# PSUM placement of the carry-key transpose and of the violation sums in the edge-count build of a GNN and mixture-of-experts kernel

A Trainium2 kernel in raw Bass, reviewed for correctness before it was run.

## The reference

~~~python
import numpy as np
import jax
import jax.numpy as jnp
def _softmax(x, axis=-1):
    return jax.nn.softmax(x, axis=axis)
def _gelu(x):
    return jax.nn.gelu(x, approximate=True)
def _silu(x):
    return jax.nn.silu(x)
def _sigmoid(x):
    return jax.nn.sigmoid(x)
def _layernorm(x, axis=-1, eps=1e-05):
    m = jnp.mean(x, axis=axis, keepdims=True)
    v = jnp.var(x, axis=axis, keepdims=True)
    return (x - m) / jnp.sqrt(v + eps)
def _scatter_add(tgt, idx, src, axis=0):
    return tgt.at[idx].add(src)
def _segment_sum(src, seg, n):
    return jax.ops.segment_sum(src, seg, n)
kernel_name = 'mk_gnn_ffn_d1_gnn_r8_61dbb5'
def setup_inputs(seed: int=0):
    np.random.seed(seed)
    _w = jnp.asarray
    def _rec_inputs():
        import jax
        import jax.numpy as jnp
        _gk = jax.random.key(seed)
        x = -0.0002117 + 1 * jax.random.normal(jax.random.fold_in(_gk, 1), (1250, 512), jnp.float32)
        _s = jax.random.randint(jax.random.fold_in(_gk, 2), (20000,), 0, 1250, jnp.int32)
        _d = jax.random.randint(jax.random.fold_in(_gk, 3), (20000,), 0, 1250, jnp.int32)
        _loop = jnp.arange(1250, dtype=jnp.int32)
        src = jnp.concatenate([_s, _d, _loop])
        dst = jnp.concatenate([_d, _s, _loop])
        _o = jnp.argsort(dst, stable=True)
        src = src[_o]
        dst = dst[_o]
        return (x, src, dst)
    x, src, dst = _rec_inputs()
    def _L0_gnn_setup():
        import jax, jax.numpy as jnp
        import numpy as np
        N = 6250
        E = 200000
        IN_DIM, HID, LAT = (512, 128, 64)
        DEC_DIMS = [128, 256]
        OUT_DIM = 512
        def _glorot(key, shape):
            fan_in, fan_out = (shape[1], shape[0])
            lim = (6.0 / (fan_in + fan_out)) ** 0.5
            return jax.random.uniform(key, shape, jnp.float32, -lim, lim)
        def gcn_conv(x, W, b, src, dst, n):
            h = x @ W.T
            loop = jnp.arange(n, dtype=src.dtype)
            s = jnp.concatenate([src, loop])
            d = jnp.concatenate([dst, loop])
            deg = jnp.zeros((n,), h.dtype).at[d].add(1.0)
            dinv = jnp.where(deg > 0, deg ** (-0.5), 0.0)
            norm = dinv[s] * dinv[d]
            msg = h[s] * norm[:, None]
            out = jax.ops.segment_sum(msg, d, num_segments=n)
            return out + b
        key = jax.random.key(seed)
        ks = jax.random.split(key, 12)
        x = jax.random.normal(ks[0], (N, IN_DIM), jnp.float32)
        edge_index = jax.random.randint(ks[1], (2, E), 0, N, jnp.int64)
        W1 = _glorot(ks[2], (HID, IN_DIM))
        b1 = jnp.zeros((HID,), jnp.float32)
        W2 = _glorot(ks[3], (LAT, HID))
        b2 = jnp.zeros((LAT,), jnp.float32)
        Wd1 = _glorot(ks[4], (DEC_DIMS[0], LAT))
        bd1 = jnp.zeros((DEC_DIMS[0],), jnp.float32)
        Wd2 = _glorot(ks[5], (DEC_DIMS[1], DEC_DIMS[0]))
        bd2 = jnp.zeros((DEC_DIMS[1],), jnp.float32)
        Wd3 = _glorot(ks[6], (OUT_DIM, DEC_DIMS[1]))
        bd3 = jnp.zeros((OUT_DIM,), jnp.float32)
        return dict(x=x, edge_index=edge_index, W1=W1, b1=b1, W2=W2, b2=b2, Wd1=Wd1, bd1=bd1, Wd2=Wd2, bd2=bd2, Wd3=Wd3, bd3=bd3)
    _L0_gnn_all = _L0_gnn_setup()
    _L0_gnn_in = {k: v for k, v in _L0_gnn_all.items() if k in ('W1', 'b1', 'W2', 'b2', 'Wd1', 'bd1', 'Wd2', 'bd2', 'Wd3', 'bd3')}
    del _L0_gnn_all
    def _L0_ffn_setup():
        import jax, jax.numpy as jnp
        import numpy as np
        NUM_EXPERTS = 8
        TOP_K = 2
        key = jax.random.key(seed)
        k0, k1, k2, k3, k4 = jax.random.split(key, 5)
        sl, bs, hs, ffn = (256, 2, 512, 256)
        T = sl * bs
        x = jax.random.normal(k0, (sl, bs, hs), jnp.float32)
        expert_weights = jax.random.uniform(k1, (T, TOP_K), jnp.float32)
        expert_indices = jax.random.randint(k2, (T, TOP_K), 0, NUM_EXPERTS)
        w1 = jax.random.normal(k3, (NUM_EXPERTS, hs, ffn), jnp.float32) * hs ** (-0.5)
        w2 = jax.random.normal(k4, (NUM_EXPERTS, ffn, hs), jnp.float32) * ffn ** (-0.5)
        return dict(x=x, expert_weights=expert_weights, expert_indices=expert_indices, w1=w1, w2=w2)
    _L0_ffn_all = _L0_ffn_setup()
    _L0_ffn_in = {k: v for k, v in _L0_ffn_all.items() if k in ('expert_weights', 'expert_indices', 'w1', 'w2')}
    del _L0_ffn_all
    return {'x': x, 'src': src, 'dst': dst, 'L0_gnn_W1': _L0_gnn_in['W1'], 'L0_gnn_b1': _L0_gnn_in['b1'], 'L0_gnn_W2': _L0_gnn_in['W2'], 'L0_gnn_b2': _L0_gnn_in['b2'], 'L0_gnn_Wd1': _L0_gnn_in['Wd1'], 'L0_gnn_bd1': _L0_gnn_in['bd1'], 'L0_gnn_Wd2': _L0_gnn_in['Wd2'], 'L0_gnn_bd2': _L0_gnn_in['bd2'], 'L0_gnn_Wd3': _L0_gnn_in['Wd3'], 'L0_gnn_bd3': _L0_gnn_in['bd3'], 'L0_ffn_expert_weights': _L0_ffn_in['expert_weights'], 'L0_ffn_expert_indices': _L0_ffn_in['expert_indices'], 'L0_ffn_w1': _L0_ffn_in['w1'], 'L0_ffn_w2': _L0_ffn_in['w2']}
def reference(x, src, dst, L0_gnn_W1, L0_gnn_b1, L0_gnn_W2, L0_gnn_b2, L0_gnn_Wd1, L0_gnn_bd1, L0_gnn_Wd2, L0_gnn_bd2, L0_gnn_Wd3, L0_gnn_bd3, L0_ffn_expert_weights, L0_ffn_expert_indices, L0_ffn_w1, L0_ffn_w2):
    import jax
    import jax.numpy as jnp
    def _L0_gnn_ref(x, edge_index, W1, b1, W2, b2, Wd1, bd1, Wd2, bd2, Wd3, bd3):
        import jax, jax.numpy as jnp
        import numpy as np
        N = 6250
        E = 200000
        IN_DIM, HID, LAT = (512, 128, 64)
        DEC_DIMS = [128, 256]
        OUT_DIM = 512
        def _glorot(key, shape):
            fan_in, fan_out = (shape[1], shape[0])
            lim = (6.0 / (fan_in + fan_out)) ** 0.5
            return jax.random.uniform(key, shape, jnp.float32, -lim, lim)
        def gcn_conv(x, W, b, src, dst, n):
            h = x @ W.T
            loop = jnp.arange(n, dtype=src.dtype)
            s = jnp.concatenate([src, loop])
            d = jnp.concatenate([dst, loop])
            deg = jnp.zeros((n,), h.dtype).at[d].add(1.0)
            dinv = jnp.where(deg > 0, deg ** (-0.5), 0.0)
            norm = dinv[s] * dinv[d]
            msg = h[s] * norm[:, None]
            out = jax.ops.segment_sum(msg, d, num_segments=n)
            return out + b
        src, dst = (edge_index[0], edge_index[1])
        n = x.shape[0]
        h = gcn_conv(x, W1, b1, src, dst, n)
        h = jax.nn.relu(h)
        z = gcn_conv(h, W2, b2, src, dst, n)
        y = jax.nn.relu(z @ Wd1.T + bd1)
        y = jax.nn.relu(y @ Wd2.T + bd2)
        return y @ Wd3.T + bd3
    def _L0_ffn_ref(x, expert_weights, expert_indices, w1, w2):
        import jax, jax.numpy as jnp
        import numpy as np
        NUM_EXPERTS = 8
        TOP_K = 2
        in_shape = x.shape
        hs = in_shape[-1]
        x_flat = x.reshape(-1, hs)
        T = x_flat.shape[0]
        flat_ids = expert_indices.reshape(-1)
        order = jnp.argsort(flat_ids)
        bin_ids = flat_ids[order]
        token_ids = order // TOP_K
        xg = x_flat[token_ids]
        y = jnp.zeros_like(xg)
        for e in range(NUM_EXPERTS):
            h = jax.nn.gelu(xg @ w1[e], approximate=False)
            y = jnp.where((bin_ids == e)[:, None], h @ w2[e], y)
        w = expert_weights.reshape(-1)[order][:, None]
        out = jnp.zeros((T, hs), x.dtype).at[token_ids].add(w * y)
        return out.reshape(in_shape)
    edge_index = jnp.stack([src, dst])
    x = x + _L0_gnn_ref(_layernorm(x, axis=-1), edge_index, L0_gnn_W1, L0_gnn_b1, L0_gnn_W2, L0_gnn_b2, L0_gnn_Wd1, L0_gnn_bd1, L0_gnn_Wd2, L0_gnn_bd2, L0_gnn_Wd3, L0_gnn_bd3)
    x = x + _L0_ffn_ref(_layernorm(x, axis=-1)[None], L0_ffn_expert_weights, L0_ffn_expert_indices, L0_ffn_w1, L0_ffn_w2)[0]
    return x
_drawn_inputs = setup_inputs
def setup_inputs(seed=0):
    import zlib
    import numpy as np
    out = dict(_drawn_inputs(seed))
    spreads = {'L0_gnn_b1': (0.0, 0.612),
     'L0_gnn_b2': (0.0, 0.31),
     'L0_gnn_bd1': (0.0, 0.269),
     'L0_gnn_bd2': (0.0, 0.1),
     'L0_gnn_bd3': (0.0, 0.1)}
    factors = {'L0_gnn_W1': 5.068}
    for name, (base, spread) in spreads.items():
        noise = np.random.default_rng([zlib.crc32(name.encode()), seed]).standard_normal(out[name].shape)
        drawn = base * np.exp(spread * noise) if base else spread * noise
        out[name] = jnp.asarray(drawn.astype(out[name].dtype))
    for name, factor in factors.items():
        out[name] = (out[name] * factor).astype(out[name].dtype)
    return out
~~~

## The kernel before

This version failed with a data race:

~~~text
PsumBankConflict: PSUM bank conflict (core 0): Activation READ(bank2) and the earlier PE WRITE(bank2) both use PSUM bank 2, partitions 0-31, and nothing orders them: the earlier instruction is PE instruction #25 and engine Activation is only synchronized with PE instructions through #20. Two engines may not access one 2048-byte PSUM bank within the same 32-partition quadrant at the same time, reads included and whether or not their bytes overlap (here partitions 0-127 on PE and 0-127 on Activation): the bank is one single-ported RAM per partition and the hardware does not arbitrate. On trn2 the NEFF runs to completion and NRT reports TRAINIUM_NC_ERROR_TYPE_PSUM_COLLISION (NRT_EXEC_COMPLETED_WITH_ERR, code 1004), a colliding read can return corrupted data and a colliding Activation or DVE write is mostly dropped; measured for every pairing of a PE write, an Activation read or write and a DVE read or write in one block, clean across quadrants and across banks. Order the two with a semaphore wait, or put them on different banks. (neuron-cc's scheduler fences such pairs, in a pass concourse does not run; Tile serializes the accesses to each PSUM bank.)
Prior Instruction I-1970 :  PE Matmult wait:S[s_carry_row]>=1 out=[dt.float32@bank2_set+324:[[512, 128], [1, 40]]] in=[dt.bfloat16@ident_bf_set+1:[[128, 81], [2, 40]], dt.bfloat16@at2_set+4096:[[12800, 81], [1, 128]]] start_tensor_calc=True stop_tensor_calc=True tile_size=(128, 128) tile_position=(0, 0)  update:S[s_carryT]++1
[cut]
~~~

Parts that the change does not touch are left out, as marked.

~~~python
from contextlib import ExitStack
import concourse.bass as bass
from concourse import mybir
ALU = mybir.AluOpType
ACT = mybir.ActivationFunctionType
AX = mybir.AxisListType
F32 = mybir.dt.float32
BF16 = mybir.dt.bfloat16
FP16 = mybir.dt.float16
F32R = mybir.dt.float32r
I32 = mybir.dt.int32
P = 128
EPS = 1e-5
def ceil_div(a, b):
    return -(-a // b)
def gnn_moe(nc, x, src, dst, W1T, b1, W2T, b2, Wd1T, bd1, Wd2T, bd2, Wd3T, bd3, gate_w, gate_i,
            w1, w2, out):
    N, D = x.shape
    E = src.shape[0]
    HID, LAT = W1T.shape[1], W2T.shape[1]
    DEC1, DEC2 = Wd1T.shape[1], Wd2T.shape[1]
    T, TOPK = gate_w.shape
    NE, _, FF = w1.shape
    KD, KF = D // P, FF // P
    CH = ceil_div(N, P)
    TAIL = N - (CH - 1) * P
    NP = CH * P
    TC = T // P
    WINDOW = 8
    COLS = CH * WINDOW
    BATCH = 8
    ROWT = 4
    ROWS = ceil_div(E, ROWT * P)
    TILES = ROWS * ROWT
    NBATCH = ceil_div(TILES, BATCH)
    WIDE = 40
    WIDE_LAST = 48
    NPW = NP + 24
    SLOTS = 160
    MORE = SLOTS - P
    J = TC * TOPK
    RING = 4
    BUILD_BANKS = 4
    NWIN = ceil_div(NP, WINDOW)
    FULL = E // (ROWT * P)
    LEFT = E - FULL * ROWT * P
    NO_SOURCE = 8191
    FULL_BATCHES = NBATCH - 1
    LAST_TILES = TILES - FULL_BATCHES * BATCH
    FIRSTS = ceil_div(E, P)
    assert CH * WIDE_LAST <= 512 and T % P == 0 and ROWS <= P and N + WIDE_LAST <= NPW and NWIN * WINDOW == NP
    assert RING == BUILD_BANKS and LEFT > 0 and ROWS == FULL + 1 and BATCH == 2 * ROWT and LAST_TILES == ROWT
    HEAD = 32
    TRANSPOSED = [1 + 3 * c for c in range(CH)]
    PROJECTED = [3 + 3 * c for c in range(CH)]
    CENTRED = 2
    assert (NBATCH - 1 - HEAD) % BUILD_BANKS == 0 and HEAD % BUILD_BANKS == 0 and HEAD > PROJECTED[-1]
    SPANS = [(a, min(512, NP - a)) for a in range(0, NP, 512)]
    CHUNKS = [(a // P, (a + n) // P) for a, n in SPANS]
    assert len(SPANS) == 3 and SPANS[0][1] == T
    ctx = ExitStack()
    with ctx:
        def sb(name, shape, dt=F32):
            return ctx.enter_context(nc.sbuf_tensor(name, shape, dt))
        def sb2(name, shape, dt, second):
            with nc.sbuf_tensor(name, shape, dt) as first:
# ... lines 67 to 69 left out
        def sem(name):
            return ctx.enter_context(nc.semaphore(name))
        bank = [ctx.enter_context(nc.psum_tensor(f"bank{i}", [P, 512], F32)) for i in range(8)]
# ... lines 73 to 102 left out
        W_HI = 3
# ... lines 104 to 109 left out
        RING_LEN = max(RING * BATCH * (P + COLS), 5 * NP + J * SLOTS)
# ... lines 111 to 119 left out
        H_RAW = 3
# ... lines 121 to 123 left out
        TP = NBATCH * BATCH
# ... lines 125 to 134 left out
        NV = 3 * ROWT + 2
        viol = sb("viol", [ROWS, NV])
        NZ = FULL_BATCHES + 3
# ... lines 138 to 149 left out
        SWEPT = 4
        sweep = xn[:, :, :].rearrange("p a n -> p (a n)").bitcast(BF16).rearrange("p (i n) -> p i n", i=SWEPT)
        XG = 3
# ... lines 153 to 196 left out
        x2_rows = nc.dram_tensor("x2_rows", [T, D], F32).ap()
        y_rows = nc.dram_tensor("y_rows", [NE * SLOTS, D], F32).ap()
# ... lines 199 to 324 left out
        NEARLY = 6
        NCONST = 9
        SOON = 16
        PAD_ROW = (ROWS - 1) // 32 * 32
        NWG = 10
        HALF = ceil_div(CH, 2)
        HALVES = [(0, HALF), (HALF, CH)]
        WARM = 16
# ... lines 333 to 336 left out
        def by_row(of, a, b):
            return of[:, 0:TILES].rearrange("p (t r) -> p t r", t=ROWT)[:, :, a:b].unsqueeze(3).to_broadcast(
                [P, ROWT, b - a, 2])
        def is_slow(eng):
# ... lines 341 to 366 left out
        def _(sp):
# ... lines 368 to 370 left out
            sp.dma_start(next_first[0:ROWS - 1, :],
                         dst[rowlen:(ROWS - 1) * rowlen + 1:rowlen].rearrange("(r a) -> r a", a=1),
                         allow_slow_non_contiguous=True).then_inc(s_next, 16)
            for c in range(CH):
                n = P if c < CH - 1 else TAIL
# ... lines 376 to 428 left out
        def _(pool):
            nc.gpsimd.memset(ident_bf[:, :], 0.0).then_inc(s_early, 1)
            nc.gpsimd.memset(zeros_bf[:, :], 0.0).then_inc(s_early, 1)
            nc.gpsimd.memset(ones_bf[:, :], 1.0).then_inc(s_early, 1)
            pool.wait_ge(s_early, 3)
            nc.gpsimd.affine_select(out=ident_bf[:, :], in_=ident_bf[:, :], compare_op=ALU.not_equal, fill=1.0, base=0,
                                    pattern=[[-1, P]], channel_multiplier=1).then_inc(s_early, 1)
            nc.gpsimd.iota(iota_slots[:, :], pattern=[[1, SLOTS]], base=0, channel_multiplier=0,
                           allow_small_or_imprecise_dtypes=True).then_inc(s_early, 1)
            nc.gpsimd.memset(one[:, :], 1.0).then_inc(s_early, 1)
            nc.gpsimd.memset(ident[:, :], 0.0).then_inc(s_const, 1)
            nc.gpsimd.memset(w1c[:, :, HID], 1.0).then_inc(s_const, 1)
# ... lines 441 to 445 left out
            pool.wait_ge(s_first_f, 3)
            nc.gpsimd.tensor_tensor(viol[:, 0:ROWT], last_f[:, :], first_f[:, 0:ROWT], ALU.subtract).then_inc(s_viol, 1)
            nc.gpsimd.tensor_tensor(viol[:, ROWT:2 * ROWT], first_f[:, 1:ROWT + 1], first_f[:, 0:ROWT],
                                    ALU.subtract).then_inc(s_viol, 1)
            nc.gpsimd.tensor_tensor(viol[:, 2 * ROWT:3 * ROWT], last_f[:, :], first_f[:, 1:ROWT + 1],
                                    ALU.subtract).then_inc(s_viol, 1)
            nc.gpsimd.tensor_tensor(viol[:, 3 * ROWT:3 * ROWT + 1], last_f[:, 2:3], first_f[:, ROWT:ROWT + 1],
                                    ALU.subtract).then_inc(s_viol, 1)
            pool.wait_ge(s_viol, 4)
            nc.gpsimd.tensor_scalar(viol[:, 0:2 * ROWT], viol[:, 0:2 * ROWT], float(WINDOW - 1), None,
                                    ALU.is_gt).then_inc(s_viol, 1)
            nc.gpsimd.tensor_scalar(viol[:, 2 * ROWT:3 * ROWT], viol[:, 2 * ROWT:3 * ROWT], 0.0, None,
                                    ALU.is_gt).then_inc(s_viol, 1)
            nc.gpsimd.tensor_scalar(viol[:, 3 * ROWT:3 * ROWT + 1], viol[:, 3 * ROWT:3 * ROWT + 1], 0.0, None,
                                    ALU.is_ge).then_inc(s_viol, 1)
            pool.wait_ge(s_first, 1)
            nc.gpsimd.tensor_scalar(first_viol[:, 0:FULL_BATCHES], shift[:, BATCH - 1:FULL_BATCHES * BATCH:BATCH],
                                    float(WIDE - WINDOW), None, ALU.is_gt).then_inc(s_first_viol, 1)
            nc.gpsimd.tensor_scalar(first_viol[:, FULL_BATCHES:FULL_BATCHES + 1], shift[:, TILES - 1:TILES],
                                    float(WIDE_LAST - WINDOW), None, ALU.is_gt).then_inc(s_first_viol, 1)
            nc.gpsimd.tensor_scalar(first_viol[:, FULL_BATCHES + 1:FULL_BATCHES + 2], first_i[:, 0:1],
                                    0.0, None, ALU.is_gt).then_inc(s_first_viol, 1)
            nc.gpsimd.tensor_scalar(first_viol[:, FULL_BATCHES + 2:FULL_BATCHES + 3],
                                    first_i[:, FULL_BATCHES * BATCH:FULL_BATCHES * BATCH + 1],
                                    float(NP - WIDE_LAST), None, ALU.is_lt).then_inc(s_first_viol, 1)
            nc.gpsimd.iota(expert_no[:, :], pattern=[[1, NE]], base=0, channel_multiplier=0,
                           allow_small_or_imprecise_dtypes=True).then_inc(s_const, 1)
            nc.gpsimd.iota(token_no[:, :], pattern=[[P, TC]], base=0, channel_multiplier=1,
                           allow_small_or_imprecise_dtypes=True).then_inc(s_const, 1)
            nc.gpsimd.memset(chosen[:, J], 0.0).then_inc(s_const, 1)
            nc.gpsimd.affine_select(out=before[:, :], in_=ones_bf[:, :], compare_op=ALU.is_gt, fill=0.0, base=0,
# ... lines 477 to 523 left out
        def _(dve):
            chain = [0]
            def link(ins):
                chain[0] += 1
                ins.then_inc(s_dve, 1)
# ... lines 529 to 533 left out
            v.memset(first_i[:, FIRSTS:], N).then_inc(s_edge_pad, 1)
            v.memset(key2[:, TILES:TP], -1.0)
            v.memset(lo2[:, TILES:TP], 0.0)
            i_src, i_dst = edges[:, 0, :], edges[:, 1, :]
            dve.wait_ge(s_src, 32)
            link(v.tensor_scalar(hi_row, i_src, 0x1F80, 4, ALU.bitwise_and, ALU.logical_shift_right))
            v.scalar_tensor_tensor(lo_row, hi_row, -16.0, i_src, ALU.mult, ALU.add).then_inc(s_lo_row, 1)
            dve.wait_ge(s_dst, 32)
            dve.wait_ge(s_next, 16)
            v.tensor_copy(first_f[:, 0:ROWT], i_dst[:, 0:rowlen:P]).then_inc(s_first_f, 1)
            v.tensor_copy(first_f[:, ROWT:], next_first[:, :]).then_inc(s_first_f, 1)
            v.tensor_copy(last_f[:, :], i_dst[:, P - 1:rowlen:P]).then_inc(s_first_f, 1)
            dve.wait_ge(s_first_f, 2)
            for t in range(ROWT):
                v.scalar_tensor_tensor(key_row[:, t * P:(t + 1) * P], i_dst[:, t * P:(t + 1) * P], first_f[:, t:t + 1],
                                       hi_row[:, t * P:(t + 1) * P], ALU.subtract, ALU.add).then_inc(s_key_row, 1)
            v.scalar_tensor_tensor(carry_row, i_dst[:, rowlen - P:], first_f[:, ROWT:], hi_row[:, rowlen - P:],
                                   ALU.subtract, ALU.add).then_inc(s_carry_row, 1)
            dve.wait_ge(s_firsts, 16)
            link(v.tensor_tensor(shift[:, :].rearrange("p (b t) -> p b t", t=BATCH),
                                 first_i[:, :].rearrange("p (b t) -> p b t", t=BATCH),
                                 first_i[:, 0:TP:BATCH].unsqueeze(2).to_broadcast([1, NBATCH, BATCH]), ALU.subtract))
            v.tensor_copy(column_i[:, :], first_i[:, 0:TP:BATCH])
            n = FULL_BATCHES * BATCH
            v.tensor_scalar(shift_i[:, 0:n], shift[:, 0:n], float(WIDE - WINDOW), 0.0, ALU.min, ALU.max)
            v.tensor_scalar(shift_i[:, n:], shift[:, n:], float(WIDE_LAST - WINDOW), 0.0, ALU.min,
                            ALU.max).then_inc(s_first, 1)
            def keep_keys(a, b):
                return v.tensor_copy(by_tile(key2, a, b), by_row(bank[3], a, b))
            def one_hots(slot, lo, key, first):
                for hot, of, n, a in ((hot_src, lo, P, 0), (hot_dst, key, COLS, first)):
                    last = v.tensor_tensor(hot[:, slot].rearrange("p t (n a) -> p t n a", a=2),
                                           iota_slots[:, a:a + n].rearrange("p (n a) -> p n a", a=2).unsqueeze(1)
                                           .to_broadcast([P, BATCH, n // 2, 2]),
                                           of.unsqueeze(2).to_broadcast([P, BATCH, n // 2, 2]),
                                           ALU.is_equal)
                return last
            dve.wait_ge(s_early, NEARLY)
            dve.wait_ge(s_keyT, 1)
            link(keep_keys(0, SOON))
            dve.wait_ge(s_lo, 1)
            for b in range(NBATCH):
                if b >= RING - 1:
                    dve.wait_ge(s_summed, b - RING + 2)
                t0 = b * BATCH
                one_hots(b % RING, lo2[:, t0:t0 + BATCH], key2[:, t0:t0 + BATCH], 0).then_inc(s_ready, 1)
                if b == 0:
                    link(keep_keys(SOON, ROWS))
                    dve.wait_ge(s_carryT, 1)
                    v.tensor_tensor(hot_carry[:, :, :],
                                    iota_slots[:, 0:COLS:WINDOW].unsqueeze(1).to_broadcast([P, FULL_BATCHES, CH]),
                                    bank[2][:, TILES:TILES + FULL_BATCHES].unsqueeze(2)
                                    .to_broadcast([P, FULL_BATCHES, CH]),
                                    ALU.is_equal).then_inc(s_carry, 1)
                    dve.wait_ge(s_lo, 2)
                if b == 1:
                    v.tensor_tensor(falls[:, 0:rowlen - 1], i_dst[:, 1:rowlen], i_dst[:, 0:rowlen - 1],
                                    ALU.is_lt).then_inc(s_falls, 1)
                if b == 3:
                    dve.wait_ge(s_violT, 1)
                    link(v.tensor_copy(first_viol[:, NZ:], bank[3][0:1, TILES:TILES + NV]))
                    dve.wait_ge(s_first_viol, 4)
                    link(v.tensor_reduce(n_viol[:, :], first_viol[:, :], AX.X, ALU.max))
                    v.tensor_scalar(slow_i[:, :], n_viol[:, :], 1.0, None, ALU.min).then_inc(s_slow, 1)
                if b == CENTRED:
                    dve.wait_ge(s_colsum, 1)
                    v.scalar_tensor_tensor(w1c[:, :, 0:HID], bank[7][:, 0:HID].unsqueeze(1).to_broadcast([P, KD, HID]),
                                           -1.0 / D, w1t_sb[:, :, :], ALU.mult, ALU.add).then_inc(s_w1c, 1)
            slow = is_slow(dve)
            with dve.If(slow != 0):
                dve.wait_ge(s_summed, NBATCH)
                dve.wait_ge(s_placed, NBATCH)
                v.tensor_copy(frow[:, 0], edges[:, 1, :]).then_inc(s_gen_rows, 1)
                v.tensor_copy(frow[:, 1], hi_row).then_inc(s_gen_rows, 1)
                v.memset(base_t[:, :], 0.0).then_inc(s_gen_begin, 1)
                v.memset(skey[:, 0, TILES:TP], -float(2 * NP)).then_inc(s_gen_begin, 1)
                v.memset(hi_win[:, TILES:TP], 0.0).then_inc(s_gen_begin, 1)
                dve.wait_ge(s_gen_rowT, 1)
                for to, of in ((skey[:, 0], bank[0]), (hi_win, bank[1])):
                    v.tensor_copy(to[:, 0:TILES].rearrange("p (r t) -> p t r", t=ROWT),
                                  of[:, 0:TILES].rearrange("p (t r) -> p t r", t=ROWT)).then_inc(s_gen_begin, 1)
                dve.wait_ge(s_gen_begin, 5)
                steps = 6
                with dve.Fori(0, NWIN) as w:
                    turn = [0]
                    def again(ins):
                        turn[0] += 1
                        ins.then_inc(s_gen_dve, 1)
                        dve.wait_ge(s_gen_dve, w * steps + turn[0])
                    again(v.tensor_scalar(skey[:, 1], skey[:, 0], base_t[:, :], None, ALU.subtract))
                    again(v.tensor_scalar(skey[:, 2], skey[:, 1], float(WINDOW), None, ALU.is_lt))
                    again(v.scalar_tensor_tensor(skey[:, 2], skey[:, 1], 0.0, skey[:, 2], ALU.is_ge, ALU.mult))
                    again(v.scalar_tensor_tensor(skey[:, 1], skey[:, 1], 1.0, hi_win, ALU.add, ALU.add))
                    again(v.tensor_tensor(key2[:, :, :], skey[:, 1].unsqueeze(2).to_broadcast([P, TP, 2]),
                                          skey[:, 2].unsqueeze(2).to_broadcast([P, TP, 2]), ALU.mult))
                    v.tensor_scalar(base_t[:, :], base_t[:, :], float(WINDOW), None, ALU.add).then_inc(s_gen_dve, 1)
                    with dve.Fori(0, NBATCH) as b:
                        dve.wait_ge(s_gen_dve, w * steps + steps)
                        dve.wait_ge(s_gen_used, w * NBATCH + b + 1)
                        one_hots(0, lo2[:, bass.ds(b * BATCH, BATCH)], key2[:, bass.ds(b * BATCH, BATCH)],
                                 1).then_inc(s_gen_ready, 1)
                    dve.wait_ge(s_gen_at, w + 1)
                    v.tensor_tensor(at2[:, :, bass.ds(w * WINDOW, WINDOW)], bank[0][:, 0:COLS].rearrange("p (c n) -> p c n", c=CH),
                                    at[:, :, bass.ds(w * WINDOW, WINDOW)], ALU.subtract).then_inc(s_gen_at2, 1)
                dve.wait_ge(s_gen_at2, NWIN)
            dve.wait_ge(s_var, 1)
# ... lines 640 to 656 left out
            dve.wait_ge(s_gates, 32)
            link(v.tensor_copy(gif[:, :, :], gi_sb[:, :, :]))
            gif_j = gif[:, :, :].rearrange("p c k -> p (c k)")
            v.tensor_tensor(chosen[:, 0:J], expert_no[:, :].unsqueeze(1).to_broadcast([P, J, NE]),
                            gif_j.unsqueeze(2).to_broadcast([P, J, NE]), ALU.is_equal).then_inc(s_chosen, 1)
            dve.wait_ge(s_wg, 16 * NWG)
            for c in range(CH):
                last = v.tensor_tensor(x_sb[:, c], x_sb[:, c], bd3_sb[:, :], ALU.add)
            link(last)
            for c in range(TC):
                for k in range(TOPK):
                    last = v.tensor_scalar(gate_part[:, k, c], expert_no[:, :], gif[:, c, k:k + 1], gw_sb[:, c, k:k + 1],
                                           ALU.is_equal, ALU.mult)
            link(last)
            link(v.tensor_tensor(gate[:, :, :], gate_part[:, 0], gate_part[:, 1], ALU.add))
            routed = [0]
            def route(ins):
# ... lines 674 to 678 left out
            v.tensor_tensor(chosen_token[:, :, :].rearrange("p (c k) e -> p c (k e)", k=TOPK),
                            chosen[:, 0:J].rearrange("p (c k) e -> p c (k e)", k=TOPK),
                            token_no[:, :].unsqueeze(2).to_broadcast([P, TC, TOPK * NE]), ALU.mult).then_inc(s_rank_hot, 1)
            v.tensor_reduce(load[:, 0:1], bank[7][:, J * NE:(J + 1) * NE], AX.X, ALU.max)
            v.tensor_reduce(load[:, 1:2], bank[7][:, J * NE:(J + 1) * NE], AX.X, ALU.add)
# ... lines 684 to 700 left out
            def scale_h2(i):
                a, b = CHUNKS[i]
                dve.wait_ge(s_h2, i + 1)
                v.tensor_tensor(g2[:, a:b], bank[H2_BANK[i]][:, 0:(b - a) * LAT].rearrange("p (c n) -> p c n", n=LAT),
                                dinv_col[:, a:b].unsqueeze(2).to_broadcast([P, b - a, LAT]), ALU.mult).then_inc(s_g2, 1)
            def rest_h2(i):
                a, b = CHUNKS[i]
# ... lines 708 to 751 left out
            for c in range(CH):
                dve.wait_ge(s_d3, c + 1)
                v.tensor_tensor(x_sb[:, c], x_sb[:, c], bank[4 + c % 4][:, 0:D], ALU.add).then_inc(s_x2, 1)
                if c < TC:
                    dve.wait_ge(s_x2, c + 1)
                    link(v.bn_stats(stats[:, c], x_sb[:, c]))
                    ins = v.bn_aggr(mv[:, c], stats[:, c])
                    if c == TC - 1:
                        ins.then_inc(s_mv2, 1)
                        dve.wait_ge(s_mv2, 1)
                        dve.wait_ge(s_std2, 1)
                        link(v.reciprocal(rstd[:, 0, 0:TC], rstd[:, 1, 0:TC]))
                        v.scalar_tensor_tensor(rstd[:, 1, 0:TC], mv[:, 0:TC, 0], -1.0, rstd[:, 0, 0:TC],
                                               ALU.mult, ALU.mult).then_inc(s_rstd2, 1)
# ... lines 766 to 834 left out
        def _(act):
# ... lines 836 to 838 left out
            act.dma_start(first_i[:, 0:FIRSTS], dst[0:(FIRSTS - 1) * P + 1:P].rearrange("(a n) -> a n", a=1),
                          allow_slow_non_contiguous=True).then_inc(s_firsts, 16)
            act.dma_start(w1t_sb[:, :, :], W1T.rearrange("(k p) n -> p k n", p=P)).then_inc(s_w1, 16)
            act.wait_ge(s_early, NEARLY)
            nc.scalar.activation(table_use[:, :], one[:, :], ACT.Sqrt)
            def keep_sources(a, b):
                nc.scalar.copy(by_tile(lo2, a, b), by_row(bank[2], a, b)).then_inc(s_lo, 1)
# ... lines 846 to 874 left out
            for b in range(HEAD):
# ... lines 876 to 878 left out
                if b == 0:
                    act.wait_ge(s_falls, 1)
                    nc.scalar.activation(sweep[0:ROWS, 0, 0:rowlen - 1], falls[:, 0:rowlen - 1], ACT.Identity,
                                         accum_out=viol[:, NV - 1:NV]).then_inc(s_fallen, 1)
                if b in TRANSPOSED:
                    keep_transposed(TRANSPOSED.index(b))
                elif b in PROJECTED:
                    keep_h(PROJECTED.index(b))
                elif (b - 2) // 3 < CH and b >= 2:
                    sum_squares((b - 2) // 3)
            with act.Fori(0, (FULL_BATCHES - HEAD) // BUILD_BANKS) as it:
                column = columns(it * BUILD_BANKS + HEAD, BUILD_BANKS)
                for j in range(BUILD_BANKS):
                    place(it * BUILD_BANKS + (HEAD + j), j, column[j])
            place(FULL_BATCHES, FULL_BATCHES % BUILD_BANKS, columns(FULL_BATCHES, 1, WIDE_LAST)[0], WIDE_LAST)
            slow = is_slow(act)
            with act.If(slow != 0):
# ... lines 896 to 999 left out
                    act.wait_ge(s_gelu_sp, e + 1)
                    if e >= 2:
                        act.wait_ge(s_down_sp, 2 * (e - 1))
                    nc.scalar.copy(hs[:, e % 2, 0], hs_raw).then_inc(s_hs_hi, 1)
                    if e >= 1:
                        keep_more_results(e - 1)
                    if e + 3 < NE:
                        first_parts(e + 3)
                    if e + 2 < NE:
                        keep_gathered(e + 2)
                    if e + 1 < NE:
                        keep_part(e + 1)
                keep_more_results(NE - 1)
            with act.If(dense != 0):
                for c in range(TC):
                    keep_tokens(c)
                for e in range(NE):
                    for k in range(KF):
                        i = KF * e + k
                        act.wait_ge(s_up, i + 1)
                        if i >= H_RAW:
                            act.wait_ge(s_hlo, i - H_RAW + 1)
                        nc.scalar.activation(h_raw[:, i % H_RAW], bank[i % 4][:, 0:T], ACT.Gelu).then_inc(s_gelu, 1)
                        act.wait_ge(s_gelu, i + 1)
                        if e >= 2:
                            act.wait_ge(s_down, TC * (e - 1))
                        nc.scalar.copy(hidden[:, e % 2, 0, k], h_raw[:, i % H_RAW]).then_inc(s_hhi, 1)
        @block.tensor
        def _(pe):
            mm = nc.tensor.matmul
            pe.wait_ge(s_early, NEARLY)
            for i in range(WARM):
                mm(bank[i % BUILD_BANKS][:, 0:CH * WIDE], ones_bf[:, :], zeros_bf[:, 0:1].to_broadcast([P, CH * WIDE]),
                   start=True, stop=True)
            pe.wait_ge(s_lo_row, 1)
            for t in range(ROWT):
                last = mm(bank[2][:, t * ROWS:(t + 1) * ROWS], lo_row[:, t * P:(t + 1) * P], ident_bf[0:ROWS, 0:ROWS],
                          start=True, stop=True)
            last.then_inc(s_loT, 1)
            for t in range(ROWT):
                pe.wait_ge(s_key_row, t + 1)
                last = mm(bank[3][:, t * ROWS:(t + 1) * ROWS], key_row[:, t * P:(t + 1) * P], ident_bf[0:ROWS, 0:ROWS],
                          start=True, stop=True)
            last.then_inc(s_keyT, 1)
            pe.wait_ge(s_carry_row, 1)
            mm(bank[2][:, TILES:TILES + FULL_BATCHES], carry_row, ident_bf[0:ROWS, 1:2 * FULL_BATCHES:2],
               start=True, stop=True).then_inc(s_carryT, 1)
            def column_sums():
                pe.wait_ge(s_w1, 16)
                for k in range(KD):
                    last = mm(bank[7][:, 0:HID], one[:, 0:1].to_broadcast([P, P]), w1t_sb[:, k],
                              start=(k == 0), stop=(k == KD - 1))
                last.then_inc(s_colsum, 1)
            def sum_violations():
                pe.wait_ge(s_viol, 7)
                pe.wait_ge(s_fallen, 1)
                mm(bank[3][0:1, TILES:TILES + NV], one[0:ROWS, :], viol[:, :], start=True, stop=True).then_inc(s_violT, 1)
            def transpose_features(c):
                pe.wait_ge(s_x[c], 16)
                if c == CH - 1:
                    pe.wait_ge(s_xpad, 1)
                if c == 0:
                    pe.wait_ge(s_const, 3)
                if c >= 2:
                    pe.wait_ge(s_xnt, c - 1)
                for k in range(KD):
                    last = nc.tensor.transpose(bank[4 + c % 2][:, k * P:(k + 1) * P], x_sb[:, c, k * P:(k + 1) * P], ident[:, :])
                last.then_inc(s_xnT, 1)
            def project(c):
                if c == 0:
                    pe.wait_ge(s_w1c, 1)
                    pe.wait_ge(s_const, 3)
                pe.wait_ge(s_xnt, c + 1)
                if c >= 2:
                    pe.wait_ge(s_hsb, c - 1)
                for k in range(KD):
                    last = mm(bank[6 + c % 2][:, 0:HID + 1], xnt[:, k, c * P:(c + 1) * P], w1c[:, k],
                              start=(k == 0), stop=(k == KD - 1))
                last.then_inc(s_h, 1)
            def sum_batch(b, j, wide=WIDE, tiles=BATCH):
                _, shifts = nc.values_load_multi_w_load_instructions(
                    shift_i[0:1, bass.ds(b * BATCH + 1, tiles - 1)], engines=[pe.engine], min_val=0, max_val=wide - WINDOW,
                    skip_runtime_bounds_check_because="shifts are kept in the window when they are made")
                pe.wait_ge(s_ready, b + 1)
                if not (isinstance(b, int) and b < BUILD_BANKS):
                    pe.wait_ge(s_placed, b - BUILD_BANKS + 1)
                acc = bank[j][:, 0:CH * wide]
                ends = wide != WIDE
                if ends:
                    mm(acc, ident_bf[:, :], zeros_bf[:, 0:1].to_broadcast([P, CH * wide]), start=True, stop=False)
                acc = acc.rearrange("p (c n) -> p c n", n=wide)
                first = isinstance(b, int) and b == 0
                for t in range(tiles):
                    to = acc[:, :, bass.ds(shifts[t - 1], WINDOW)] if t else acc[:, :, 0:WINDOW]
                    last = mm(to, hot_src[:, j, t], hot_dst[:, j, t], start=(t == 0 and not ends),
                              stop=(first and t == tiles - 1), skip_group_check=True)
                if not first:
                    if isinstance(b, int) and b == 1:
                        pe.wait_ge(s_carry, 1)
                    last = mm(acc[:, :, 0], hot_src[:, (j - 1) % RING, BATCH - 1],
                              hot_carry[:, bass.ds(b - 1, 1)].rearrange("p a c -> p (a c)"), start=False, stop=True,
                              skip_group_check=True)
                last.then_inc(s_summed, 1)
            pe.wait_ge(s_first, 1)
            for b in range(HEAD):
# ... lines 1105 to 1113 left out
                elif b in PROJECTED:
                    project(PROJECTED.index(b))
            with pe.Fori(0, (FULL_BATCHES - HEAD) // BUILD_BANKS) as it:
                for j in range(BUILD_BANKS):
                    sum_batch(it * BUILD_BANKS + (HEAD + j), j)
            sum_batch(FULL_BATCHES, FULL_BATCHES % BUILD_BANKS, WIDE_LAST, LAST_TILES)
            slow = is_slow(pe)
            pe.wait_ge(s_placed, NBATCH)
            with pe.If(slow != 0):
# ... lines 1123 to 1131 left out
                with pe.Fori(0, NWIN) as w:
                    pe.wait_ge(s_gen_free, w + 1)
                    mm(bank[0][:, 0:COLS], ident_bf[:, :], zeros_bf[:, :], start=True, stop=False)
                    with pe.Fori(0, NBATCH) as b:
                        pe.wait_ge(s_gen_ready, w * NBATCH + b + 1)
                        for t in range(BATCH):
                            last = mm(bank[0][:, 0:COLS], hot_src[:, 0, t], hot_dst[:, 0, t], start=False, stop=False)
                        last.then_inc(s_gen_used, 1)
                    mm(bank[0][:, 0:COLS], ident_bf[:, :], zeros_bf[:, :], start=False, stop=True).then_inc(s_gen_sum, 1)
                    pe.wait_ge(s_gen_at2, w + 1)
                    pe.sem_inc(s_gen_free, 1)
            def degrees(counts):
                for c in range(CH):
                    for s in range(CH):
                        mm(bank[3][:, c:c + 1], counts[:, s, c * P:(c + 1) * P], ones_bf[:, 0:1],
                           start=False, stop=False)
            mm(bank[3][:, 0:CH], ident_bf[:, :], zeros_bf[:, 0:CH], start=True, stop=False)
            degrees(at)
            with pe.If(slow != 0):
                degrees(at2)
            mm(bank[3][:, 0:CH], ident_bf[:, :], zeros_bf[:, 0:CH], start=False, stop=True).then_inc(s_deg, 1)
            def spread_dinv():
                for i, (a, b) in enumerate(CHUNKS):
                    for c in range(a, b):
                        last = mm(bank[i][:, (c - a) * P:(c - a + 1) * P], dinv_col[:, c:c + 1].to_broadcast([P, P]), ident[:, :],
                                  start=True, stop=True)
                    last.then_inc(s_dinvT, 1)
            def neighbours(parts, wait_part, done, after_span, after_first=None, before_last=None):
                def add(counts, k, s, spans):
                    for i in spans:
                        a, n = SPANS[i]
                        mm(bank[4 + i][:, 0:n], parts[k][:, s], counts[:, s, a:a + n],
                           start=(counts is at and k == 0 and s == 0), stop=False)
                def add_own(k, c, stop=False):
                    i = c * P // 512
                    return mm(bank[4 + i][:, c * P - SPANS[i][0]:(c + 1) * P - SPANS[i][0]], parts[k][:, c], ident_bf[:, :],
                              start=False, stop=stop)
                last_k = len(parts) - 1
# ... lines 1170 to 1199 left out
            def product_h2(i):
# ... lines 1201 to 1204 left out
                for c in range(a, b):
                    last = mm(bank[H2_BANK[i]][:, (c - a) * LAT:(c - a + 1) * LAT], h1t[:, c * P:(c + 1) * P], w2t_sb[:, :],
                              start=True, stop=True)
                last.then_inc(s_h2, 1)
            def rank_assignments():
                pe.wait_ge(s_chosen, 1)
                mm(bank[7][:, 0:(J + 1) * NE], before[:, :], chosen[:, :, :].rearrange("p j e -> p (j e)"), start=True, stop=False)
                for j in range(J):
                    last = mm(bank[7][:, (j + 1) * NE:(J + 1) * NE].rearrange("p (a e) -> p a e", e=NE), ones_bf[:, :],
                              chosen[:, j:j + 1].to_broadcast([P, J - j, NE]), start=False, stop=(j == J - 1))
                last.then_inc(s_ranks, 1)
            def rows_of_slots():
                pe.wait_ge(s_rank_hot, J + 1)
                for a, b, at_col in ((0, P, 0), (P, SLOTS, NE)):
                    for j in range(J):
                        last = mm(bank[0][0:b - a, at_col:at_col + NE], rank_hot[:, j, a:b], chosen_token[:, j],
                                  start=(j == 0), stop=(j == J - 1))
                last.then_inc(s_rows_sum, 1)
# ... lines 1223 to 1236 left out
            def decode1(i):
                a, n = SPANS[i]
                pe.wait_ge(s_zt, i + 1)
                if i == 2:
                    pe.wait_ge(s_y1, 1)
                mm(bank[D1_BANK[i]][:, 0:n], wd1t_sb[:, :], zt[:, a:a + n], start=True, stop=True).then_inc(s_d1, 1)
            def decode2(i):
                a, n = SPANS[i]
                pe.wait_ge(s_y1, i + 1)
                for k in range(2):
                    if i >= 1:
                        pe.wait_ge(s_y2, 2 * (i - 1) + k + 1)
                    mm(bank[k][:, 0:n], wd2t_sb[:, k * P:(k + 1) * P], y1t[:, a:a + n], start=True, stop=True).then_inc(s_d2, 1)
            def decode3(c):
                pe.wait_ge(s_y2, 2 * (c * P // 512) + 2)
# ... lines 1252 to 1255 left out
                for k in range(2):
                    last = mm(bank[4 + c % 4][:, 0:D], y2t[:, k, c * P:(c + 1) * P], wd3t_sb[:, k], start=(k == 0), stop=(k == 1))
                last.then_inc(s_d3, 1)
            def transpose_tokens(c):
# ... lines 1260 to 1278 left out
            def product(acc, lhs, rhs, cuts):
                passes = [(k, a, b) for k in range(cuts) for a, b in ((0, 0), (0, 1), (1, 0))]
                for i, (k, a, b) in enumerate(passes):
                    last = mm(acc, lhs(a, k), rhs(b, k), start=(i == 0), stop=(i == len(passes) - 1))
                return last
            with pe.If(sparse != 0):
# ... lines 1285 to 1295 left out
                def up_slots(e):
# ... lines 1297 to 1299 left out
                    for m in range(KF):
# ... lines 1301 to 1303 left out
                        for k in range(KD):
                            mm(acc[:, 0:2 * SLOTS], w1_hi[:, k, m * P:(m + 1) * P],
                               xg_t[:, e % 2, k].rearrange("p h t -> p (h t)"), start=(k == 0), stop=False)
                        for k in range(KD):
# ... lines 1308 to 1354 left out
def kernel(x, src, dst, L0_gnn_W1, L0_gnn_b1, L0_gnn_W2, L0_gnn_b2, L0_gnn_Wd1, L0_gnn_bd1, L0_gnn_Wd2,
# ... lines 1356 to 1369 left out
    for name, a in given.items():
        a = np.ascontiguousarray(a)
        arrays[f"in_{name}"] = a
        args[name] = nc.dram_tensor(f"in_{name}", a.shape, mybir.dt.from_np(a.dtype), kind="ExternalInput").ap()
    out = nc.dram_tensor("out", arrays["in_x"].shape, F32, kind="ExternalOutput").ap()
# ... lines 1375 to 1378 left out
~~~

## The change

The adjacency build transposes the per-row edge keys on the tensor engine. It also produces two small extra results: the carry keys, which link each batch of tiles to the next, and a column sum of the sortedness checks. The change gives those two results PSUM banks of their own, bank 6 for the carry keys and bank 5 for the violation sums. They no longer share banks 2 and 3 with the source and destination keys and with the batch accumulators. Banks 5 and 6 are idle until the feature transposes and projections begin a few batches later.

~~~diff
--- before.py
+++ after.py
@@ -581,18 +581,18 @@
                     link(keep_keys(SOON, ROWS))
                     dve.wait_ge(s_carryT, 1)
                     v.tensor_tensor(hot_carry[:, :, :],
                                     iota_slots[:, 0:COLS:WINDOW].unsqueeze(1).to_broadcast([P, FULL_BATCHES, CH]),
-                                    bank[2][:, TILES:TILES + FULL_BATCHES].unsqueeze(2)
+                                    bank[6][:, 0:FULL_BATCHES].unsqueeze(2)
                                     .to_broadcast([P, FULL_BATCHES, CH]),
                                     ALU.is_equal).then_inc(s_carry, 1)
                     dve.wait_ge(s_lo, 2)
                 if b == 1:
                     v.tensor_tensor(falls[:, 0:rowlen - 1], i_dst[:, 1:rowlen], i_dst[:, 0:rowlen - 1],
                                     ALU.is_lt).then_inc(s_falls, 1)
                 if b == 3:
                     dve.wait_ge(s_violT, 1)
-                    link(v.tensor_copy(first_viol[:, NZ:], bank[3][0:1, TILES:TILES + NV]))
+                    link(v.tensor_copy(first_viol[:, NZ:], bank[5][0:1, 0:NV]))
                     dve.wait_ge(s_first_viol, 4)
                     link(v.tensor_reduce(n_viol[:, :], first_viol[:, :], AX.X, ALU.max))
                     v.tensor_scalar(slow_i[:, :], n_viol[:, :], 1.0, None, ALU.min).then_inc(s_slow, 1)
                 if b == CENTRED:
@@ -1041,9 +1041,9 @@
                 last = mm(bank[3][:, t * ROWS:(t + 1) * ROWS], key_row[:, t * P:(t + 1) * P], ident_bf[0:ROWS, 0:ROWS],
                           start=True, stop=True)
             last.then_inc(s_keyT, 1)
             pe.wait_ge(s_carry_row, 1)
-            mm(bank[2][:, TILES:TILES + FULL_BATCHES], carry_row, ident_bf[0:ROWS, 1:2 * FULL_BATCHES:2],
+            mm(bank[6][:, 0:FULL_BATCHES], carry_row, ident_bf[0:ROWS, 1:2 * FULL_BATCHES:2],
                start=True, stop=True).then_inc(s_carryT, 1)
             def column_sums():
                 pe.wait_ge(s_w1, 16)
                 for k in range(KD):
@@ -1052,9 +1052,9 @@
                 last.then_inc(s_colsum, 1)
             def sum_violations():
                 pe.wait_ge(s_viol, 7)
                 pe.wait_ge(s_fallen, 1)
-                mm(bank[3][0:1, TILES:TILES + NV], one[0:ROWS, :], viol[:, :], start=True, stop=True).then_inc(s_violT, 1)
+                mm(bank[5][0:1, 0:NV], one[0:ROWS, :], viol[:, :], start=True, stop=True).then_inc(s_violT, 1)
             def transpose_features(c):
                 pe.wait_ge(s_x[c], 16)
                 if c == CH - 1:
                     pe.wait_ge(s_xpad, 1)
~~~

## The check

The check is the build for the chip, then a run in the instruction-level simulator with its race detector on. The run must end, and the outputs must be finite and agree with the reference within bounds. The ways it can end:

A. it passes
B. a data race: two accesses to the same memory (SBUF, PSUM or DRAM) that nothing orders, a PSUM bank conflict among them
C. a semaphore race: a wait that different increments can meet, or an increment or clear that is not ordered with a wait and can change what the wait sees
D. deadlock or hang: instructions wait on each other for ever, whether the build finds the cycle, the simulator stops, or the run times out
E. NaN or inf turns up in an output or on the way
F. wrong values: finite, but they differ from the reference by more than the check allows
G. a read of memory that was never written or still holds another tile's data, or an access out of bounds
H. the build refuses the kernel: no space, an operand or instruction that the hardware rules do not allow, or a check of the builder such as low-precision accumulation
I. the chip stops the program with an error

## The review, before the run

The sizes are N=1250, E=41250, ROWS=81, TILES=324, NBATCH=41 and FULL_BATCHES=40. `TRANSPOSED` is 1, 4, 7, … and `PROJECTED` is 3, 6, 9, ….

**The reported conflict.** PE instructions 1–16 are the warm-up, 17–20 the source transposes, 21–24 the key transposes, and 25 the carry product. ACT waits for `s_loT` (through #20) and reads bank 2 in `keep_sources`. The carry product now writes bank 6, so nothing after #20 touches bank 2 until `sum_batch(2)`. That batch waits for `s_ready` 3. DVE passes `dve.wait_ge(s_lo, 2)` in trip 0, before it can raise `s_ready` to 2, so both ACT reads are ordered first. DVE's carry read also leaves bank 2, which removes a possible ACT/DVE overlap there.

**Bank 6.**
- The warm-up uses banks 0–3 only, so the carry product is the first access.
- DVE reads the bank in trip 0 after `dve.wait_ge(s_carryT, 1)` and raises `s_carry`.
- PE waits for `s_carry` in `sum_batch(1)`.
- The next writer is `project(0)` at b=3, which also waits for `s_w1c`, raised by DVE in trip 2. Write, read and rewrite are ordered.

**Bank 5.**
- `sum_violations` writes partition 0, columns 0–13. DVE reads them in trip 3 after `s_violT`.
- The next writer is `transpose_features(1)`, since `bank[4 + c % 2]` with c=1 is bank 5, at b=4. It has no `s_xnt` wait, because that needs c >= 2.
- Its order comes from `sum_batch(4)`, which needs `s_ready` 5. DVE raises that after the copy out of bank 5.
- This holds if `sum_batch(b)` precedes the transpose inside PE's trip. The visible tail is an `elif b in PROJECTED` chain with no batch call after it, so the batch must come earlier. ACT's loop appears to have the same order.
- The call to `sum_violations` is in omitted lines. It must come before PE blocks on `s_ready` 5. Its inputs do not depend on that: `s_fallen` follows DVE trip 1 and ACT trip 0.

**Bank 3.** DVE finishes `keep_keys(SOON, ROWS)` in trip 0, and `sum_batch(3)` needs `s_ready` 4. The violation result no longer sits under batch 3's accumulator or under ACT's `place(3)`.

**Bank 7.** `column_sums` is read by DVE in trip 2, and `project(1)` comes at b=6. This is safe.

**PSUM flags.** Both moved products use `start=True, stop=True`. The later users begin their own groups, with `start=(k == 0)` in `project` and with transposes in bank 5. No open group shares either bank.

**Shapes.** `ident_bf[0:ROWS, 1:2 * FULL_BATCHES:2]` has 40 columns and selects rows 1, 3, …, 79, which matches `bank[6][:, 0:FULL_BATCHES]` on both sides. NV is 14, and every column of `viol` is written: 13 by Pool and the last by ACT's `accum_out`. The DVE operation has one PSUM input, which the Trainium skill's page "PSUM — Partial Sum Buffer" allows.

**Counts.** `s_viol` reaches 4+3=7, `s_first_viol` reaches 4, `s_key_row` reaches 4 and `s_early` reaches 6. The hot ring is safe: before batch b, DVE waits for `s_summed` >= b-2. That covers batch b-3's carry read of the slot being rewritten.

**Numerics.** Real keys stay below 80 and carry keys are small integers, so bf16 holds them exactly. The padding source gives a high part of 504, which matches no column. Columns left stale in an accumulator are finite and are overwritten by the next batch's placement. The last batch is zero-filled.

**Least trust.** The omitted PE head-loop lines deserve the least trust, because they place `sum_violations`. Next is the discarded ACT output `sweep[0:ROWS, 0, …]`, whose slot a nearby `sum_squares` may reuse. The earlier run stopped too soon to check anything after the first bank-2 read.

Chances: A 0.73, B 0.12, C 0.02, D 0.03, E 0.01, F 0.05, G 0.02, H 0.01, I 0.01.

Forecast: A

## The result

The version failed with a data race.

~~~text
RaceCondition: Single-core race (core 0)
WRITE(square) without proper synchronization with prior op READ(square) which is Pool instruction #34, but this WRITE is only synchronized with Pool instructions through #27.
Prior Instruction I-235 :  PL TensorScalarPtr out=[dt.float32@var_eps_set:[[10, 128], [1, 10]]] in=[dt.float32@square_set:[[10, 128], [1, 10]], 0.001953125, 0.00001] op0=AluOpType.mult reverse0=False op1=AluOpType.add reverse1=False apply_transpose=False is_tensor_scalar_addr=False is_scalar_tensor_tensor=False is_tensor_tensor_scan=False negate_second_output=False  update:S[s_moments]++1
Current Instruction I-1497 : ACT Activation wait:S[s_square]>=6 out=[dt.bfloat16@xn_set+512:[[2048, 128], [1, 512]], dt.float32@square_set+9:[[10, 128], [1, 1]]] in=[dt.float32@x_sb_set+4608:[[5120, 128], [1, 512]], dt.float32@x_sb_set+4608:[[5120, 128], [1, 1]], -1, 0] func=ActivationFunctionType.Square  update:S[s_square]++1
~~~

## The repair

A later version passed the same check. Against the failing version:

~~~diff
--- before.py
+++ after.py
@@ -878,19 +878,19 @@
                 place(b, b % BUILD_BANKS, column[b % BUILD_BANKS])
                 if b == 0:
                     act.wait_ge(s_falls, 1)
                     nc.scalar.activation(sweep[0:ROWS, 0, 0:rowlen - 1], falls[:, 0:rowlen - 1], ACT.Identity,
                                          accum_out=viol[:, NV - 1:NV]).then_inc(s_fallen, 1)
                 if b in TRANSPOSED:
                     keep_transposed(TRANSPOSED.index(b))
                 elif b in PROJECTED:
                     keep_h(PROJECTED.index(b))
-                elif (b - 2) // 3 < CH and b >= 2:
+                elif b >= 2 and (b - 2) % 3 == 0:
                     sum_squares((b - 2) // 3)
             with act.Fori(0, (FULL_BATCHES - HEAD) // BUILD_BANKS) as it:
                 column = columns(it * BUILD_BANKS + HEAD, BUILD_BANKS)
                 for j in range(BUILD_BANKS):
                     place(it * BUILD_BANKS + (HEAD + j), j, column[j])
             place(FULL_BATCHES, FULL_BATCHES % BUILD_BANKS, columns(FULL_BATCHES, 1, WIDE_LAST)[0], WIDE_LAST)
             slow = is_slow(act)
             with act.If(slow != 0):
                 with act.Fori(0, NWIN) as w:
@@ -1086,25 +1086,25 @@
                 acc = bank[j][:, 0:CH * wide]
                 ends = wide != WIDE
                 if ends:
                     mm(acc, ident_bf[:, :], zeros_bf[:, 0:1].to_broadcast([P, CH * wide]), start=True, stop=False)
                 acc = acc.rearrange("p (c n) -> p c n", n=wide)
                 first = isinstance(b, int) and b == 0
                 for t in range(tiles):
                     to = acc[:, :, bass.ds(shifts[t - 1], WINDOW)] if t else acc[:, :, 0:WINDOW]
                     last = mm(to, hot_src[:, j, t], hot_dst[:, j, t], start=(t == 0 and not ends),
-                              stop=(first and t == tiles - 1), skip_group_check=True)
+                              stop=(first and t == tiles - 1), skip_group_check=not ends)
                 if not first:
                     if isinstance(b, int) and b == 1:
                         pe.wait_ge(s_carry, 1)
                     last = mm(acc[:, :, 0], hot_src[:, (j - 1) % RING, BATCH - 1],
                               hot_carry[:, bass.ds(b - 1, 1)].rearrange("p a c -> p (a c)"), start=False, stop=True,
-                              skip_group_check=True)
+                              skip_group_check=not ends)
                 last.then_inc(s_summed, 1)
             pe.wait_ge(s_first, 1)
             for b in range(HEAD):
                 if b == 3:
                     pe.wait_ge(s_slow, 1)
                 sum_batch(b, b % BUILD_BANKS)
                 if b == 0:
                     column_sums()
                 if b == 1:
~~~

## Which parts matter

Each of these was run through the same check:

- only the part of the repair at lines 1095 to 1095 (from `stop=(first and t == tiles - 1), skip_group_check=True)`) of the failing version: failed with a data race, as before
- only the part of the repair at lines 1101 to 1101 (from `skip_group_check=True)`) of the failing version: failed with a data race, as before
- the repair without its part at lines 887 to 887 (from `elif (b - 2) // 3 < CH and b >= 2:`) of the failing version: failed with a data race, as before
- the repair without its part at lines 1095 to 1095 (from `stop=(first and t == tiles - 1), skip_group_check=True)`) of the failing version: passed the check

## Why

The fault is in ACT's head loop, in a line the change does not touch: `elif (b - 2) // 3 < CH and b >= 2:`. Integer division bounds the chunk number but does not require `b - 2` to be a multiple of 3.

N is 1250, so CH is 10, and HEAD is 32. Over b = 0..31:

- `TRANSPOSED` takes 1, 4, …, 28.
- `PROJECTED` takes 3, 6, …, 30.
- The residue 2, 5, …, 29 gives `sum_squares(0)` to `sum_squares(9)`, one per chunk.
- b = 31 would continue the `TRANSPOSED` series, but that list ends at 28. It falls through to the last branch, where (31 - 2) // 3 = 9 is below 10. `sum_squares(9)` therefore runs a second time.

The tool's text fits this call. The racing ACT Square reads `x_sb_set+4608`, which is 9 × 512, and writes `square_set+9`. The prior operation is a Pool instruction that reads all ten columns of `square` into `var_eps`. Of `square`, that read needs only the ten intended sums, so it does not wait for the second call of `sum_squares(9)` at b = 31. The extra ACT write can then land on column 9 while Pool reads it, with nothing to order the two. The instruction's printed wait is only `wait:S[s_square]>=6`, and ACT is known to be ordered only through Pool #27, while the read is #34.

The same `elif` stands in the version before. That version stopped at the bank 2 conflict. The new report is a different race, and the repaired version passes with the moves to banks 5 and 6 unchanged, so the check finds no fault in those moves.

The repair's `elif b >= 2 and (b - 2) % 3 == 0:` cures the fault. Over the 32 trips, the old and new conditions select the same calls except at b = 31. The surplus write no longer exists, so the checker is not merely silenced.

The runs agree. The repair without this line fails as before, so the line is necessary. The two `skip_group_check=not ends` edits concern PE's last batch:

- Either one alone leaves the race.
- The repair without the edit at line 1095 passes, so that edit plays no part.
- The edit at line 1101 was not tested by leaving it out. By the code, it changes a check argument of a matmul and touches neither `square` nor ACT. The `elif` alone should therefore be enough to remove this race (not run).

Not settled: the bodies of `sum_squares` and of the Pool section around the read are left out, so Pool's exact wait is inferred. It is also not shown whether the surplus store into `sweep`, which shares bytes with `xn`, or the eleventh increment of `s_square` would have caused trouble later.

## On a chip

The overlap could happen on a chip too, because the engines are unsynchronized and nothing orders ACT's write with Pool's read. The repeated Square has the same operands and should store the same sum in column 9, so the value Pool reads would probably be unharmed. This is a reading of the code and the tool's operand list; no chip run is shown, and the stray store into the bytes of `xn` was not traced.

## The review in hindsight

The review forecast A and gave B a chance of 0.12. The step that is missing is a count of the loop's branches. The opening line is right as far as it goes: "`TRANSPOSED` is 1, 4, 7, … and `PROJECTED` is 3, 6, 9, ….", with no end written for either series. It did not count the trips that reach the third branch. HEAD = 32, CH = 10 and the printed `elif (b - 2) // 3 < CH and b >= 2:` were all available. Listing trips 28 to 31 would have shown that 31 is in neither list and that 29 // 3 is 9, the chunk already summed at b = 29.

The review did note that "The earlier run stopped too soon to check anything after the first bank-2 read." Its traces covered the PSUM banks, several semaphore counts and the hot ring, but not ACT's head loop trip by trip. It mentioned `sum_squares` merely as a possible reuser of a `sweep` slot and never counted its calls.

Pool's reader of `square` is in lines left out, so the race partner could not be named. The duplicate call could have been found, and a producer that runs once too often should have raised B. The bank reasoning for the change itself held up.

## What to carry to other kernels

When a run stops at its first fault, the code after that point is still unchecked, so a fix for that fault calls for a trace of the unchanged lines too. Where an if/elif chain deals loop trips out to jobs, list the last few trips with real numbers and count how often each job runs. A test such as `(b - 2) // 3 < CH` limits the quotient but lets leftover trips through, and a producer that runs once too often can write behind a consumer that waits only for the intended count.
